# A change to a kernel

A Trainium2 kernel in raw Bass. Each change is traced through the code before it is run; then its result is given, and at the end why.

## The inputs

The reference program's inputs, by name, type and shape:

~~~text
L0_attn_x: float32 [16, 256, 128]
L0_attn_Wq: float32 [128, 128]
L0_attn_Wk: float32 [128, 128]
L0_attn_Wv: float32 [128, 128]
L0_attn_Wbeta: float32 [128, 4]
L0_attn_Wo: float32 [128, 128]
L0_attn_g_norm: float32 [32]
L0_ffn_W_r: float32 [128, 128]
L0_ffn_W_k: float32 [128, 128]
L0_ffn_W_v: float32 [128, 128]
L0_ffn_mu_r: float32 [128]
L0_ffn_mu_k: float32 [128]
L1_attn_Wq: float32 [8, 16, 128, 64]
L1_attn_bq: float32 [8, 16, 64]
L1_attn_Wk: float32 [8, 16, 128, 64]
L1_attn_bk: float32 [8, 16, 64]
L1_attn_Wv: float32 [8, 16, 128, 64]
L1_attn_bv: float32 [8, 16, 64]
L1_attn_Wo: float32 [8, 1024, 128]
L1_attn_bo: float32 [8, 128]
L1_attn_ln1_s: float32 [8, 128]
L1_attn_ln1_b: float32 [8, 128]
L1_attn_W1: float32 [8, 128, 512]
L1_attn_b1: float32 [8, 512]
L1_attn_W2: float32 [8, 512, 128]
L1_attn_b2: float32 [8, 128]
L1_attn_ln2_s: float32 [8, 128]
L1_attn_ln2_b: float32 [8, 128]
L1_ffn_weight: float32 [128, 128]
L1_ffn_ln_gamma: float32 [128]
L1_ffn_ln_beta: float32 [128]
L2_attn_Wq: float32 [128, 128]
L2_attn_bq: float32 [128]
L2_attn_Wk: float32 [128, 128]
L2_attn_bk: float32 [128]
L2_attn_Wv: float32 [128, 128]
L2_attn_bv: float32 [128]
L2_ffn_wi_w: float32 [512, 128]
L2_ffn_wo_w: float32 [128, 512]
L2_ffn_lora_As: float32 [8, 16, 128]
L2_ffn_lora_Bs: float32 [8, 512, 16]
L2_ffn_top_k_indices: int32 [2]
L2_ffn_top_k_values: float32 [2]
L3_attn_Wq: float32 [128, 128]
L3_attn_bq: float32 [128]
L3_attn_Wk: float32 [128, 128]
L3_attn_bk: float32 [128]
L3_attn_Wv: float32 [128, 128]
L3_attn_bv: float32 [128]
L3_attn_Wpos: float32 [128, 128]
L3_attn_Wout: float32 [128, 128]
L3_attn_bout: float32 [128]
L3_attn_u_bias: float32 [16, 8]
L3_attn_v_bias: float32 [16, 8]
L3_attn_ln_gamma: float32 [128]
L3_attn_ln_beta: float32 [128]
L3_ffn_w_gate: float32 [352, 128]
L3_ffn_w_up: float32 [352, 128]
L3_ffn_w_down: float32 [128, 352]
~~~

## The kernel

This version passes the check below. Parts that the changes do not touch are left out, as marked.

~~~python
import math
from contextlib import ExitStack
import concourse.bass as bass
import numpy as np
from concourse import mybir
F32 = mybir.dt.float32
I32 = mybir.dt.int32
BF16 = mybir.dt.bfloat16
ALU = mybir.AluOpType
ACT = mybir.ActivationFunctionType
AX = mybir.AxisListType
P = 128
B, T, D = 16, 256, 128
QT = 4
GT = QT * P
G = B * T // GT
NQ = GT // T
TQ = T // P
# ... lines 19 to 60 left out
class Ev:
    def __init__(self, sem, per=1, credit=0, base=0):
        self.sem, self.per, self.credit, self.base = sem, per, credit, base
    def wait(self, eng, t, k=None):
        eng.wait_ge(self.sem, t * self.per + ((self.per if k is None else k) + self.credit + self.base))
    def wait_free(self, eng, t, k=None):
        eng.wait_ge(self.sem, t * self.per + ((self.per if k is None else k) + self.base))
    def ended(self, groups):
        return self.base + self.credit + groups * self.per
    def grant(self, eng):
        eng.sem_inc(self.sem, self.credit)
class Step:
    def __init__(self, ev, at):
# ... lines 74 to 89 stand in the diff
            if low <= s - lag < high:
                fn(s - lag, (s - lag) % 2)
    opening()
    for layer in range(layers):
        parts = parts_of(layer)
        for s in range(G):
            if s < len(hooks):
                hooks[s](layer)
            slot(parts, s, -G if layer else 0, G)
    for s in range(G, G + 3):
        slot(parts, s, 0, G)
STAGES = ("ffn0", "attn0", "ffn0", "ffn1", "attn1", "ffn1", "ffn2", "attn2", "ffn2", "ffn3", "attn3", "ffn3")
def macaron(nc, A, out, stages=STAGES):
    ctx = ExitStack()
    with ctx:
# ... lines 105 to 109 left out
        evs, after_stage = {}, {"a0": "attn0", "f2": "ffn2"}
        def ev(name, per=1, credit=0, by=None, after=None):
            old = evs.get(after)
            if old:
                e = Ev(old.sem, per, credit, old.ended(G * stages.count(after_stage[after[:2]])) - credit)
# ... lines 115 to 121 left out
        taken = {}
        def stage_memory(stage):
# ... lines 124 to 140 left out
        stats = sb("stats", [P, 2, QT, 6])
# ... lines 142 to 163 left out
        x_written = ev("x_written", credit=2, by="vector")
        ln_stats = ev("ln_stats", per=2)
        ln_rstd = ev("ln_rstd", per=2)
        ln_applied = ev("ln_applied")
        xt_psum = ev("xt_psum", credit=2, by="tensor")
# ... lines 169 to 174 stand in the diff
                return g + n * G
            def stats_dve(g, u):
                if n:
                    x_written.wait(nc.vector, t(g) - G)
                elif isinstance(g, int) and g == 1:
                    nc.vector.wait_ge(loaded, 16)
                for q in range(QT):
                    last = nc.vector.bn_stats(stats[:, u, q, :], tile(g, q))
# ... lines 183 to 185 left out
                for q in range(QT):
                    last = nc.vector.bn_aggr(meanvar[:, u, q, :], stats[:, u, q, :])
                last.then_inc(ln_stats.sem, 1)
            def rstd_pool(g, u):
                ln_stats.wait(nc.gpsimd, t(g))
                apart(nc.gpsimd)
                nc.gpsimd.tensor_scalar(rstd[:, u, :], meanvar[:, u, :, 1], slope, offset, ALU.mult, ALU.add)\
# ... lines 193 to 196 left out
            def apply_dve(g, u):
# ... lines 198 to 209 left out
            def copy_act(g, u):
                xt_psum.wait(nc.scalar, t(g))
# ... lines 212 to 218 stand in the diff
        pos_dram = nc.dram_tensor("pos_dram", (2, 3, P, D), BF16, kind="Internal").ap()
        def gate(eng, n):
            if n:
                return lambda: x_written.wait(eng, n * G - 1)
            return None
# ... lines 224 to 231 left out
        used = set(stages)
        if "ffn0" in used:
            scratch = stage_memory("ffn0")
# ... lines 235 to 255 left out
        def ffn0(n, rep):
            stats_dve, rstd_pool, apply_dve, transpose_pe, copy_act = ln_steps(n, 1e-5)
            def rk_pe(g, u):
# ... lines 259 to 280 left out
            def v_pe(g, u):
# ... lines 282 to 287 left out
            def add_dve(g, u):
# ... lines 289 to 293 left out
                                        ALU.mult).then_inc(f0_mul.sem, 1)
# ... lines 295 to 303 stand in the diff
            w1 = load("w1", [P, P], A["L1_ffn_weight"])
# ... lines 305 to 324 left out
            def ffn1_weights_dve(dve):
                dve.wait_ge(f1_wall, 1)
                steps = [
                    lambda: nc.vector.tensor_scalar(w1s[:, 1:2], bank[:, 5, 2:3], 1.0 / (P * P), None, ALU.mult),
                    lambda: nc.vector.tensor_scalar(w1s[:, 2:3], w1s[:, 1:2], 1e-5, None, ALU.add),
                    lambda: nc.vector.reciprocal(w1s[:, 3:4], w1s[:, 2:3]),
                    lambda: nc.vector.tensor_scalar(w1q[:], w1[:], w1s[:, 3:4], MAGIC, ALU.mult, ALU.add),
# ... lines 332 to 334 left out
                for i, step in enumerate(steps):
                    step().then_inc(f1_wq, 1)
# ... lines 337 to 347 left out
        def ffn1(n, rep):
            stats_dve, rstd_pool, apply_dve, transpose_pe, _ = ln_steps(n, 1e-5, 1e-3)
# ... lines 350 to 376 left out
            def quant_dve(g, u):
# ... lines 378 to 384 left out
            def product_pe(g, u):
                s = g + rep * G
                f1_quant.wait(nc.tensor, s)
                x_written.wait_free(nc.tensor, g + n * G)
# ... lines 389 to 392 left out
            def add_dve(g, u):
                f1_psum.wait(nc.vector, g + rep * G)
                nc.vector.scalar_tensor_tensor(tiles(g), bank[:, 2 + u, :].rearrange("p (q d) -> p q d", q=QT),
                                               f1_s[:, 4:5], tiles(g), ALU.mult, ALU.add)\
                    .then_inc(x_written.sem, 1)
# ... lines 398 to 404 stand in the diff
            programs["scalar"].append(lambda e: over_groups(e, [(0, affine_act)], gate(e, n)))
        FF2, FB2, EXPERTS, RANK = 512, 4, 8, 16
        if "ffn2" in used:
            scratch = stage_memory("ffn2")
# ... lines 409 to 435 left out
            f2_relu0 = ev("f2_relu0", per=FB2)
# ... lines 437 to 462 left out
        def ffn2(n, rep):
            stats_dve, rstd_pool, apply_dve, transpose_pe, copy_act = ln_steps(n, 1e-5)
# ... lines 465 to 474 left out
            def relu_act(g, u):
                s = g + rep * G
                for f in range(FB2):
                    f2_up.wait(nc.scalar, s, f + 1)
                    nc.scalar.activation(f2_a[:, f % 2, :], bank[:, 2 + 2 * (f % 2), :], ACT.Relu)\
                        .then_inc(f2_relu0.sem, 1)
            def relu_dve(g, u):
                s = g + rep * G
                f2_psum.wait_free(nc.vector, s)
                for f in range(FB2):
# ... lines 485 to 488 left out
                    f2_relu0.wait(nc.vector, s, f + 1)
                    nc.vector.scalar_tensor_tensor(f2_h[:, u, f, :], f2_a[:, f % 2, :], topv[:, 0:1],
                                                   f2_b[:, f % 2, :], ALU.mult, ALU.add).then_inc(f2_sum.sem, 1)
            def down_pe(g, u):
                s = g + rep * G
                f2_sum.wait(nc.tensor, s)
                x_written.wait_free(nc.tensor, g + n * G)
# ... lines 496 to 501 left out
            def add_dve(g, u):
# ... lines 503 to 510 stand in the diff
            programs["scalar"].append(lambda e: over_groups(e, [(0, copy_act), (1, relu_act)], gate(e, n)))
# ... lines 512 to 514 left out
        def fp4_steps(src, dst, scale, inv, v, m, nb):
            blocks = lambda a: a.rearrange("p (n k) -> p n k", k=BLOCK)
            spread = lambda a: a.unsqueeze(2).to_broadcast([a.shape[0], nb, BLOCK])
            return [
# ... lines 519 to 525 left out
                lambda: nc.vector.tensor_tensor(v, v, m, ALU.add),
# ... lines 527 to 530 left out
        if "ffn3" in used:
            scratch = stage_memory("ffn3")
# ... lines 533 to 546 left out
            f3_nb = sb("f3_nb", [P, 2, QT])
# ... lines 548 to 557 left out
            f3_upc = scratch("f3_upc", [P, 2, QT, FF3])
            f3_xq = scratch("f3_xq", [P, 2, QT, D])
# ... lines 560 to 566 stand in the diff
            f3_xabs = ev("f3_xabs", after="f2_relu1")
            f3_habs = ev("f3_habs", after="f2_up")
# ... lines 569 to 577 left out
            def ffn3_weights_dve(dve, first, many):
                for j, (w, rows, cols) in list(enumerate(W_JOBS))[first:first + many]:
# ... lines 580 to 583 left out
                    for k, step in enumerate(steps):
                        step().then_inc(f3_wstep, 1)
                        dve.wait_ge(f3_wstep, j * FP4_STEPS + k + 1)
        def ffn3(n, rep):
            stats_dve, rstd_pool, _, _, copy_act = ln_steps(n, 1e-5)
            by_block = lambda a: a.rearrange("p (n k) -> p n k", k=BLOCK)
            spread = lambda a, nb: a.unsqueeze(2).to_broadcast([P, nb, BLOCK])
            def bias_pool(g, u):
                s = g + rep * G
                ln_rstd.wait(nc.gpsimd, g + n * G)
                nc.gpsimd.tensor_tensor(f3_nb[:, u, :], meanvar[:, u, :, 0], rstd[:, u, :], ALU.mult)\
                    .then_inc(f3_bias.sem, 1)
                f3_bias.wait(nc.gpsimd, s, 1)
                apart(nc.gpsimd)
                nc.gpsimd.tensor_scalar(f3_nb[:, u, :], f3_nb[:, u, :], -1.0, None, ALU.mult).then_inc(f3_bias.sem, 1)
            def apply_act(g, u):
                f3_bias.wait(nc.scalar, g + rep * G)
# ... lines 601 to 625 left out
            def x_round_dve(g, u):
# ... lines 627 to 643 left out
            def up_pe(qs):
                def fn(g, u):
                    s = g + rep * G
                    xt_ready.wait(nc.tensor, g + n * G)
                    if n and isinstance(g, int) and g == 0:
                        x_written.wait(nc.tensor, n * G - 1)
# ... lines 650 to 655 left out
            def silu_act(qs):
                def fn(g, u):
                    s = g + rep * G
                    if qs[0] == 0:
                        if n and isinstance(g, int) and g == 0:
                            x_written.wait(nc.scalar, n * G - 1)
# ... lines 662 to 701 left out
            def h_scale_dve(g, u):
# ... lines 703 to 708 left out
            def turn_pe(i):
                r0, rows = F3B[i]
                def fn(g, u):
# ... lines 712 to 714 left out
                    if i == 0:
                        x_written.wait(nc.tensor, g + n * G - 1)
# ... lines 717 to 723 left out
                def fn(g, u):
                    s = g + rep * G
                    if i == 0:
                        f3_psum.wait_free(nc.scalar, s)
                    f3_turned.wait(nc.scalar, s, i + 1)
                    nc.scalar.activation(f3_hT[0:rows, u, i, :], bank[0:rows, 6 + i % 2, :], ACT.Copy)\
                        .then_inc(f3_copied.sem, 1)
# ... lines 731 to 739 left out
                last.then_inc(f3_psum.sem, 1)
            def add_dve(g, u):
# ... lines 742 to 750 stand in the diff
                    (2, turn_pe(2)), (2, down_pe)], gate(e, n)))
            programs["scalar"].append(lambda e: over_groups(
                e, [(2, copy_act), (2, silu_act((0, 1))), (4, copy_h_act(0)), (4, copy_h_act(1)),
                    (2, silu_act((2, 3))), (3, h_abs_act), (4, copy_h_act(2)), (1, x_abs_act), (0, apply_act)]))
        if "attn2" in used:
            scratch = stage_memory("attn2")
# ... lines 757 to 768 left out
            a2_rowr = sb("a2_rowr", [1, 2, P])
# ... lines 770 to 776 stand in the diff
            a2_sum = scratch("a2_sum", [P, 2, QT])
# ... lines 778 to 793 left out
            def rotated(dst, src):
# ... lines 795 to 797 left out
                nc.vector.tensor_tensor(b[:, :, :, 1], a[:, :, :, 1], a[:, :, :, 0], ALU.add).then_inc(a2_wstep, 1)
# ... lines 799 to 814 left out
        def attn2(n, rep):
            stats_dve, rstd_pool, _, _, _ = ln_steps(n, 1e-5)
# ... lines 817 to 820 left out
            def bias_pool(g):
# ... lines 822 to 830 left out
                nc.gpsimd.tensor_scalar(a2_nb[:, u, :], a2_nb[:, u, :], -1.0, None, ALU.mult).then_inc(a2_bias.sem, 1)
# ... lines 832 to 849 left out
            def proj_pe(g):
                u = g % 2
                xt_ready.wait(nc.tensor, g + n * G)
                if g == 0:
                    x_written.wait(nc.tensor, n * G - 1)
# ... lines 855 to 865 left out
            def rope_dve(g):
# ... lines 867 to 869 left out
                for i in range(2):
                    a2_proj.wait(nc.vector, g, i + 1)
                    nc.vector.scalar_tensor_tensor(
# ... lines 873 to 875 left out
                        ALU.add, ALU.mult).then_inc(a2_qkr.sem, 1)
            def values_dve(g):
# ... lines 878 to 880 left out
                nc.vector.tensor_tensor(a2_v[:, g % 3, :, :], bank[:, 4, :].rearrange("p (q d) -> p q d", q=QT),
                                        bv2[:].unsqueeze(1).to_broadcast([P, QT, D]), ALU.add).then_inc(a2_vr.sem, 1)
# ... lines 883 to 895 left out
                def fn(g):
                    a2_s.wait(nc.vector, g, b + 1)
                    if g >= 1:
                        a2_pr.wait(nc.vector, g - 1, b + 1)
                    nc.vector.tensor_reduce(a2_neg[:, b * TQ:(b + 1) * TQ],
                                            bank[:, 5 + b, :].rearrange("p (i t) -> p i t", i=TQ), AX.X, ALU.max,
                                            negate=True).then_inc(a2_negd.sem, 1)
# ... lines 903 to 927 left out
                def fn(g):
                    a2_t.wait(nc.scalar, g, b + 1)
                    if g >= 1:
                        a2_o.wait(nc.scalar, g - 1, b + 1)
                    nc.scalar.activation(a2_pT[:, b, :, :].rearrange("p j t -> p (j t)"), bank[:, 7, :], ACT.Copy)\
                        .then_inc(a2_tc.sem, 1)
                return fn
            def pv_pe(b):
                def fn(g):
                    a2_tc.wait(nc.tensor, g, b + 1)
                    a2_vr.wait(nc.tensor, g)
                    if b == 0:
                        x_written.wait(nc.tensor, g + n * G - 1)
# ... lines 941 to 947 left out
            def inverse_dve(g):
                a2_pr.wait(nc.vector, g)
                if g >= 2:
                    x_written.wait(nc.vector, g + n * G - 2)
                nc.vector.reciprocal(a2_inv[:, g % 2, :], a2_sum[:, g % 2, :]).then_inc(a2_invd.sem, 1)
            def add_dve(g):
                a2_o.wait(nc.vector, g)
                a2_invd.wait(nc.vector, g)
                for q in range(QT):
# ... lines 957 to 970 stand in the diff
                 (1, transpose_pe), (4, pv_pe(1))]))
# ... lines 972 to 975 left out
        if "attn0" in used:
            scratch = stage_memory("attn0")
# ... lines 978 to 1059 left out
        def attn0(n, rep):
            stats_dve, rstd_pool, apply_dve, transpose_pe, copy_act = ln_steps(n, 1e-5)
# ... lines 1062 to 1065 left out
            HEAD_ROWS = range(DK0 - 2, DK0 - 5, -1)
# ... lines 1067 to 1097 left out
            def squares_dve(g):
                a0_kept.wait(nc.vector, g)
                nc.vector.tensor_reduce(a0_rn[:], a0_sq.rearrange("p q (h k) -> p (q h) k", k=DK0),
                                        AX.X, ALU.add).then_inc(a0_ss.sem, 1)
# ... lines 1102 to 1289 left out
                def fn(g):
                    a0_p["x5"].wait(nc.scalar, g, b + 1)
                    src = first_bank(b).rearrange("p (s c) -> p s c", c=64)
                    for j in range(2):
                        last = nc.scalar.activation(a0_X5[blk(2 * j + 1), of_seq(b), blk(j)],
                                                    src[blk(2 * j), :, blk(j)], ACT.Copy)
                    last.then_inc(a0_c["x5"].sem, 1)
# ... lines 1297 to 1309 left out
                def fn(g):
                    a0_p["i21"].wait(nc.scalar, g, b + 1)
                    src = second_bank(b)[:, 0:TQ * H0 * DK0].rearrange("p (s c) -> p s c", c=DK0)
                    nc.scalar.activation(a0_I64[blk(1), of_seq(b), blk(0)], src[0:DK0, :, :], ACT.Copy, scale=-1.0)\
                        .then_inc(a0_c["i21"].sem, 1)
# ... lines 1315 to 1326 left out
                def fn(g):
                    a0_p["it5"].wait(nc.scalar, g, b + 1)
                    src = first_bank(b).rearrange("p (s c) -> p s c", c=64)
                    for j in range(2):
                        last = nc.scalar.activation(a0_It[blk(2 * j), of_seq(b), blk(2 * j + 1)],
                                                    src[blk(j), :, blk(j)], ACT.Copy, scale=-1.0)
                    last.then_inc(a0_c["it5"].sem, 1)
# ... lines 1334 to 1345 left out
                def fn(g):
                    a0_p["x6"].wait(nc.scalar, g, b + 1)
                    src = second_bank(b).rearrange("p (s c) -> p s c", c=64)
                    nc.scalar.activation(a0_X6[64:P, of_seq(b), :], src[0:64, :, :], ACT.Copy)\
                        .then_inc(a0_c["x6"].sem, 1)
                return fn
            def it6_pe(b):
                def fn(g):
                    a0_c["it5"].wait(nc.tensor, g, b + 1)
                    a0_c["x6"].wait(nc.tensor, g, b + 1)
                    for m, i in enumerate(each(b)):
                        last = nc.tensor.matmul(first_bank(b)[0:64, m * 64:(m + 1) * 64], a0_X6[:, i, :],
                                                a0_It[:, i, 64:P], start=True, stop=True)
                    last.then_inc(a0_p["it6"].sem, 1)
                return fn
            def it6_act(b):
                def fn(g):
                    a0_p["it6"].wait(nc.scalar, g, b + 1)
                    src = first_bank(b).rearrange("p (s c) -> p s c", c=64)
                    nc.scalar.activation(a0_It[0:64, of_seq(b), 64:P], src[0:64, :, :], ACT.Copy, scale=-1.0)\
                        .then_inc(a0_c["it6"].sem, 1)
# ... lines 1367 to 1382 left out
                def fn(g):
                    a0_p["e1" if c else "err"].wait(nc.scalar, g, b + 1)
                    if g >= 1 and not c:
                        a0_out.wait(nc.scalar, g - 1)
                    src = first_bank(b) if c else second_bank(b)
                    nc.scalar.activation(a0_err[:, b, c, :], src[:, 0:D], ACT.Copy)\
                        .then_inc(a0_c["e1" if c else "err"].sem, 1)
                return fn
            def state_pe(b):
                def fn(g):
                    a0_c["err"].wait(nc.tensor, g, b + 1)
                    nc.tensor.matmul(first_bank(b)[:, 0:D], a0_k[:, g % 2, b, :], a0_err[:, b, 0, :],
                                     start=True, stop=True).then_inc(a0_p["S"].sem, 1)
                return fn
            def state_act(b):
                def fn(g):
                    a0_p["S"].wait(nc.scalar, g, b + 1)
                    for h in range(H0):
                        last = nc.scalar.activation(a0_S[blk(h), b, blk(h)], first_bank(b)[blk(h), blk(h)], ACT.Copy)
                    last.then_inc(a0_c["S"].sem, 1)
                return fn
            def rest_pe(b):
                def fn(g):
                    q1 = b * TQ + 1
                    a0_c["S"].wait(nc.tensor, g, b + 1)
                    nc.tensor.matmul(second_bank(b)[:, 0:D], a0_T[:, g % 3, 2, q1 * P:(q1 + 1) * P], a0_S[:, b, :],
                                     start=True, stop=False)
                    nc.tensor.matmul(second_bank(b)[:, 0:D], NEG_IDENT, a0_vb[:, g % 2, q1, :],
                                     start=False, stop=True).then_inc(a0_p["r"].sem, 1)
                return fn
            def rest_act(b):
                def fn(g):
                    a0_p["r"].wait(nc.scalar, g, b + 1)
                    nc.scalar.activation(a0_r[:, b, :], second_bank(b)[:, 0:D], ACT.Copy, scale=-1.0)\
                        .then_inc(a0_c["r"].sem, 1)
# ... lines 1418 to 1446 left out
            def square_out_dve(g):
                a0_c["o"].wait(nc.vector, g)
                if g + 2 < G:
                    a0_sub.wait(nc.vector, g + 2, 2 * (DK0 - 2 - HEAD_ROWS[-1]) + 4)
                nc.vector.tensor_tensor(a0_os[:], a0_o[:], a0_o[:], ALU.mult).then_inc(a0_osq.sem, 1)
                a0_osq.wait(nc.vector, g, 1)
                nc.vector.tensor_reduce(a0_orn[:], by_head(a0_os[:]), AX.X, ALU.add).then_inc(a0_osq.sem, 1)
# ... lines 1454 to 1461 left out
            def norm_out_dve(g):
# ... lines 1463 to 1466 left out
            def out_turn_pe(g):
                a0_onorm.wait(nc.tensor, g)
                if g >= 1:
                    x_written.wait(nc.tensor, g - 1 + n * G)
# ... lines 1471 to 1484 left out
            def add_dve(g):
                a0_out.wait(nc.vector, g)
                nc.vector.tensor_tensor(tiles(g), bank[:, 1 - g % 2, :].rearrange("p (q d) -> p q d", q=QT), tiles(g),
                                        ALU.add).then_inc(x_written.sem, 1)
            with_parity = lambda fn: lambda g: fn(g, g % 2)
            def over_slots(parts):
                for s in range(G + 4):
                    for lag, fn in parts:
                        if 0 <= s - lag < G:
                            fn(s - lag)
            def both(step):
# ... lines 1496 to 1501 stand in the diff
                    if i >= 4:
# ... lines 1503 to 1527 left out
            def program_pe(e):
                if n:
                    x_written.wait(e, n * G - 1)
# ... lines 1531 to 1540 left out
            def program_act(e):
                over_slots(
# ... lines 1543 to 1546 left out
                    + [(0, with_parity(copy_act))] + both(lambda b: err_act(b, 1))
                    + [(2, heads_act(0, a0_zq))] + both(o_act))
            def program_dve(e):
                e.wait_ge(consts_loaded, 16 * (len(loads) - FIRST_LOADS))
                attn0_weights_dve(e)
                quantise = lambda first, many: (1, at_first(lambda: ffn3_weights_dve(e, first, many)))
# ... lines 1553 to 1559 stand in the diff
                for a in (a0_Z, a0_It, a0_I02, a0_I64, a0_X5, a0_X6, a0_S):
                    last = nc.gpsimd.memset(a[:], 0.0)
                last.then_inc(a0_zeroed, 1)
            def program_pool(e):
                over_slots([(0, with_parity(rstd_pool)), (0, at_first(clear_pool)), (4, out_pool), (1, unit_pool), (1, values_pool),
# ... lines 1565 to 1573 left out
        if "attn1" in used:
            scratch = stage_memory("attn1")
# ... lines 1576 to 1650 left out
        def attn1(n, rep):
            stats_dve, rstd_pool, apply_dve, transpose_pe, _ = ln_steps(n, 1e-5)
# ... lines 1653 to 1661 left out
            def weights_sync(sp):
# ... lines 1663 to 1683 left out
                if n:
                    x_written.wait(sp, n * G - 1)
# ... lines 1686 to 1696 left out
            def steps(layer):
# ... lines 1698 to 1780 left out
                    def fn(g, u):
                        lns[i]["applied"].wait(nc.tensor, turn(g))
                        for q in range(QT):
                            last = nc.tensor.transpose(bank[:, 0, q * P:(q + 1) * P], a1_xn[:, i, q, :], ident)
                        last.then_inc(lns[i]["back"].sem, 1)
# ... lines 1786 to 1876 left out
                    def fn(g, u):
                        t = turn(g)
                        a1_read["v"].wait(nc.gpsimd, t, i + 1)
                        nc.gpsimd.tensor_tensor(a1_kv[:, i % 4, :], a1_kv[:, i % 4, :], a1_kr[:, i % 4, :],
                                                ALU.mult)\
                            .then_inc(a1_ratio.sem, 1)
# ... lines 1883 to 1895 left out
                def norm_stats_dve(i):
                    def fn(g, u):
# ... lines 1898 to 1901 left out
                        last.then_inc(e["stats"].sem, 1)
                        e["stats"].wait(nc.vector, t, 1)
# ... lines 1904 to 1906 left out
                        last.then_inc(e["stats"].sem, 1)
                    return fn
                def norm_act(i):
                    def fn(g, u):
                        t, e = turn(g), lns[i]
                        e["rstd"].wait(nc.scalar, t)
                        for q in range(QT):
                            last = nc.scalar.activation(a1_xn[:, i, q, :], bank[:, 0, q * P:(q + 1) * P], ACT.Identity,
                                                        scale=a1_rs[:, i, q:q + 1], bias=a1_nm[:, i, q:q + 1])
                        last.then_inc(e["applied"].sem, 1)
# ... lines 1917 to 1938 left out
                def norm_rstd_pool(i):
                    def fn(g, u):
                        t, e = turn(g), lns[i]
                        e["stats"].wait(nc.gpsimd, t)
# ... lines 1943 to 1956 left out
                for w in range(NB1):
# ... lines 1958 to 2002 left out
                    if w == 2 and first_layer:
                        dve.append((-2, stats_dve))
                    if w == 3 and first_layer:
                        dve.append((-2, apply_dve))
# ... lines 2007 to 2012 left out
                    if w == 2 and first_layer:
                        pool.append((-2, rstd_pool))
# ... lines 2015 to 2021 left out
            def fin_pe(g, u):
                a1_f_copied.wait(nc.tensor, g)
                x_written.wait_free(nc.tensor, g + n * G)
                for q in range(QT):
# ... lines 2026 to 2031 stand in the diff
                                        ALU.add).then_inc(x_written.sem, 1)
            def program_pe(e):
                first_turn_pe(0, 0)
                if n:
                    x_written.wait(e, n * G - 1)
                over_layers(e, NL1, lambda layer: steps(layer)[0], NO_HOOKS)
                over_groups(e, [(0, fin_pe)])
            def program_act(e):
                if n:
                    x_written.wait(e, n * G - 1)
# ... lines 2042 to 2081 left out
            def program_dve(e):
                for step in (stats_dve, apply_dve):
                    for g in range(2):
                        step(g, g)
                def bias_qv(layer):
                    if layer:
                        a1_read["q"].wait(e, layer * G - 1)
                        a1_read["v"].wait(e, layer * G - 1)
                    nc.vector.tensor_copy(bq1[:], cols_qk[:, bass.ds((NL1 + layer) * NB1, NB1)])
# ... lines 2091 to 2097 stand in the diff
                over_layers(e, NL1, lambda layer: steps(layer)[3], NO_HOOKS)
                a1_zt.wait(e, NL1 * G - 1)
                over_groups(e, [(0, fin_pool)])
# ... lines 2101 to 2105 left out
        H3, DH3, ST, NS3 = 16, 8, 32, 4
# ... lines 2107 to 2109 left out
        if "attn3" in used:
            scratch = stage_memory("attn3")
            def half_scratch(name, shape):
                return scratch(name, shape[:-1] + [shape[-1] // 2]).bitcast(BF16)
# ... lines 2114 to 2130 left out
            a3_shift = sb("a3_shift", [P, H3])
            shift_row = sb("shift_row", [H3, D])
            shift_rest = sb("shift_rest", [H3, D])
            shift_split = sb("shift_split", [H3, 2, SPLITS, D], BF16)
            wqT3, wkT3, wvT3, woT3 = (sb(f"w3{k}T", [P, P]) for k in ("q", "k", "v", "out"))
            turns += [(w3["q"][:], [(wqT3[:], None)]), (w3["k"][:], [(wkT3[:], SC3)]),
                      (w3["v"][:], [(wvT3[:], None)]), (w3["out"][:], [(woT3[:], None)])]
# ... lines 2138 to 2145 stand in the diff
            a3_pT = scratch("a3_pT", [P, 8, TQ, T])
            a3_ng = scratch("a3_ng", [P, 4, TQ])
            a3_cT = scratch("a3_cT", [P, NQ, NS3, T])
            a3_inv = scratch("a3_inv", [P, TQ, H3])
            a3_cn = scratch("a3_cn", [P, TQ, D])
            a3_cnT = scratch("a3_cnT", [P, T])
            a3_split = half_scratch("a3_split", [P, 2, SPLITS, T])
            a3_rest = scratch("a3_rest", [P, 2, T])
            U3 = H3 * NQ
# ... lines 2155 to 2163 left out
            a3_qk_psum = ev("a3_qk_psum", per=NQ, after="a0_ss")
            a3_v_psum = ev("a3_v_psum", per=NQ, after="a0_rnd")
            a3_x1 = ev("a3_x1", per=2 * NQ, after="a0_proj")
            a3_r1 = ev("a3_r1", per=2 * NQ, after="a0_kept")
            a3_x2 = ev("a3_x2", per=2 * NQ, after="a0_turned")
            a3_x3 = ev("a3_x3", per=2 * NQ, credit=2, by="gpsimd", after="a0_act_step")
            a3_vc = ev("a3_vc", per=NQ, after="a0_unit")
            a3_kept = [ev(f"a3_kept{k}", per=16 * NQ, credit=16, by="vector") for k in range(2)]
            a3_packed = [sem(f"a3_packed{b}") for b in range(NQ)]
            a3_packed_late = [ev(f"a3_packed_late{b}", per=NPK, after=("a0_out", "a0_ocopied")[b]) for b in range(NQ)]
            a3_A = ev("a3_A", per=U3, after="a0_gram")
# ... lines 2175 to 2248 left out
        def attn3(n, rep):
            stats_dve, rstd_pool, apply_dve, transpose_pe, _ = ln_steps(n, 1e-5, 1e-5)
# ... lines 2251 to 2257 left out
            def proj_pe(b):
                def fn(g, u):
                    s = g + rep * G
                    xt_ready.wait(nc.tensor, g + n * G)
# ... lines 2262 to 2268 stand in the diff
                        .then_inc(a3_qk_psum.sem, 1)
                    for j in range(TQ):
# ... lines 2271 to 2277 left out
                def fn(g, u):
                    s = g + rep * G
                    a3_qk_psum.wait(nc.scalar, s, b + 1)
                    for k in ks:
                        a3_kept[k].wait_free(nc.scalar, s, 16 * (b + 1))
                        nc.scalar.activation(a3_split[:, k, 0, :], cols(k), ACT.Identity, bias=b3[:, k:k + 1])\
                            .then_inc(a3_x1.sem, 1)
                return fn
            def rest_dve(b, ks):
                def fn(g, u):
                    s = g + rep * G
                    a3_x1.wait(nc.vector, s, 2 * (b + 1))
                    for k in ks:
                        a3_x3.wait_free(nc.vector, s, 2 * b + k + 1)
                        nc.vector.scalar_tensor_tensor(a3_rest[:, k, :], cols(k), b3[:, k:k + 1], a3_split[:, k, 0, :],
                                                       ALU.add, ALU.subtract).then_inc(a3_r1.sem, 1)
# ... lines 2294 to 2305 left out
            def pack_sync(b):
                def fn(g, u):
                    s = g + rep * G
                    a3_s.wait(nc.sync, s - 1, H3 * (b + 1))
# ... lines 2310 to 2326 left out
            def keys_out_act(b):
                def fn(g, u):
                    s = g + rep * G
                    a3_s.wait(nc.scalar, s - 1, H3 * (b + 1))
                    a3_x3.wait(nc.scalar, s, 2 * b + KK + 1)
                    apart(nc.scalar)
                    nc.scalar.dma_start(packed_dram[b, KK].rearrange("i p t -> p i t"), a3_split[:, KK, :, :])\
                        .then_inc(a3_kept[KK].sem, 16)
                return fn
            def keys_in_act(b):
                def fn(g, u):
                    s = g + rep * G
                    a3_kept[KK].wait(nc.scalar, s, 16 * (b + 1))
                    apart(nc.scalar)
                    packed = a3_qkp[:, b, KK, :, :].rearrange("r h t -> r (h t)")
                    nc.scalar.dma_start(packed[0:KP3], by_split(packed_dram[b, KK], T)).then_inc(a3_packed[b], 16)
                return fn
            def values_act(b):
                def fn(g, u):
                    s = g + rep * G
                    a3_v_psum.wait(nc.scalar, s, b + 1)
                    a3_pv.wait(nc.scalar, s - 1, H3 * (b + 1))
                    nc.scalar.activation(a3_v[:, b, :, :, 0:DH3].rearrange("p q h k -> p (q h) k"),
                                         home(u, b)[:, 0:TQ * D].rearrange("p (n k) -> p n k", k=DH3), ACT.Copy)\
                        .then_inc(a3_vc.sem, 1)
# ... lines 2352 to 2368 left out
                def fn(g, u):
                    s = g + rep * G
                    a3_A.wait(nc.vector, s, w + 1)
                    a3_rot.wait_free(nc.vector, s, w + 1)
                    nc.vector.tensor_tensor(a3_m[:, w % 2, :], bank[:, 4, :], table[:, C_COS:C_COS + 2 * T], ALU.mult)\
                        .then_inc(a3_mul.sem, 1)
                return fn
            def rot_pool(w):
                def fn(g, u):
                    s = g + rep * G
                    a3_mul.wait(nc.gpsimd, s, w + 1)
                    a3_s.wait(nc.gpsimd, s, w - 3)
                    nc.gpsimd.tensor_tensor(a3_R[:, w % 4, :], a3_m[:, w % 2, 0:T], a3_m[:, w % 2, T:2 * T], ALU.add)\
                        .then_inc(a3_rot.sem, 1)
# ... lines 2383 to 2398 left out
                def fn(g, u):
                    s = g + rep * G
                    a3_s.wait(nc.vector, s, w + 1)
                    nc.vector.tensor_reduce(a3_ng[:, w % 4, :], bank[:, 6 + w % 2, :].rearrange("p (i t) -> p i t", i=TQ),
                                            AX.X, ALU.max, negate=True).then_inc(a3_neg.sem, 1)
# ... lines 2404 to 2425 left out
            def copy_act(w):
                def fn(g, u):
                    s = g + rep * G
                    a3_turned.wait(nc.scalar, s, w + 1)
                    a3_pv.wait(nc.scalar, s, w - 7)
                    nc.scalar.activation(a3_pT[:, w % 8, :, :].rearrange("p j t -> p (j t)"), bank[:, 2, :], ACT.Copy)\
                        .then_inc(a3_copied.sem, 1)
# ... lines 2433 to 2451 left out
                def fn(g, u):
                    s = g + rep * G
                    a3_pv.wait(nc.scalar, s, w + 1)
                    nc.scalar.activation(a3_cT[:, b, i, :], bank[:, 3, 0:T], ACT.Copy)\
                        .then_inc(a3_ctx.sem, 1)
# ... lines 2457 to 2490 left out
                def fn(g, u):
                    s = g + rep * G
                    a3_normed.wait(nc.tensor, s, b + 1)
                    for j in range(TQ):
                        last = nc.tensor.transpose(home(u, b, tail=True)[:, j * P:(j + 1) * P], a3_cn[:, j, :], ident)
                    last.then_inc(a3_again.sem, 1)
                return fn
            def again_act(b):
                def fn(g, u):
                    s = g + rep * G
                    a3_again.wait(nc.scalar, s, b + 1)
                    nc.scalar.activation(a3_cnT[:], home(u, b, tail=True)[:, 0:T], ACT.Identity, bias=bcol3[:, 4:5])\
                        .then_inc(a3_acopied.sem, 1)
# ... lines 2504 to 2515 left out
            def add_dve(b):
                def fn(g, u):
                    a3_out.wait(nc.vector, g + rep * G, b + 1)
                    at = x[:, bass.ds(g * QT + b * TQ, TQ), :]
                    nc.vector.tensor_tensor(at, bank[:, 5, 0:T].rearrange("p (q d) -> p q d", q=TQ), at, ALU.add)\
                        .then_inc(x_written.sem if b else a3_half.sem, 1)
# ... lines 2522 to 2525 left out
            for w in range(U3):
# ... lines 2527 to 2549 left out
                if v == 13:
                    dve.append((behind[0], add_dve(behind[1])))
                for at, fn in ((6, stats_dve), (10, apply_dve)):
# ... lines 2553 to 2556 left out
                of(act, copy_act, w - 2)
# ... lines 2558 to 2570 left out
                    pool.append((ahead[0], split_pool(ahead[1], v - 3)))
                if w == 7:
# ... lines 2573 to 2579 stand in the diff
                    last = nc.gpsimd.memset(a3_qkp[64:P, b, QQ, :, :], 1.0)
                last.then_inc(a3_cleared, 1)
                e.wait_ge(a3_cleared, 3 * rep + 2)
                nc.gpsimd.memset(a3_v[:, :, :, :, DH3:DH3 + 1], 1.0).then_inc(a3_cleared, 1)
                over_groups(e, pool)
            def program_act(e):
                e.wait_ge(a3_cleared, 3 * rep + 3)
                e.wait_ge(a3_w, 1)
# ... lines 2588 to 2594 stand in the diff
            def program_sync(e):
                for g in range(G):
# ... lines 2597 to 2603 left out
        emit = {"ffn0": ffn0, "ffn1": ffn1, "ffn2": ffn2, "ffn3": ffn3, "attn2": attn2, "attn3": attn3, "attn0": attn0, "attn1": attn1}
        reps = {}
        for n, name in enumerate(stages):
# ... lines 2607 to 2610 left out
        def grant(eng, name):
            for by, e in grants:
                if by == name:
                    e.grant(eng)
        with nc.Block() as block:
            @block.sync
            def _(sp):
# ... lines 2618 to 2626 left out
                for g in range(G):
                    x_written.wait(sp, (len(stages) - 1) * G + g)
# ... lines 2629 to 2644 left out
            def _(dve):
# ... lines 2646 to 2649 left out
                nc.vector.tensor_scalar(mu1[:], mu[:], -1.0, 1.0, ALU.mult, ALU.add).then_inc(mu1_done, 1)
# ... lines 2651 to 2693 left out
~~~

## The check

Each version is built for the chip and then run in the instruction-level simulator with its race detector on. The run must end, and the outputs must be finite and agree with the reference within bounds. A version can fail by a data race, a semaphore race, a deadlock, NaN or inf, wrong values, a read of memory that it has not written, or a refusal by the build. The simulator fills memory that was never written with NaN and refuses most reads of bytes that still belong to an earlier tile. The race detector takes semaphore waits and drains, with what follows from them, as order. Queue order serves between TensorE's matmuls and transposes, except in the row-tile case below; on another engine it does not order a compute instruction's write after an earlier compute instruction's read, whatever the distance. It also counts as data races, when nothing orders them, two engines on one PSUM bank and 32-partition quadrant, reads included; two matmuls from different row tiles of one tiling mode into one bank and quadrant; and two Pool instructions in which different Q7 cores both read or both write the same 16 partitions, the cores being counted from each operand's start partition. A wait on an engine's compute instruction covers its earlier compute instructions. Most reads of SBUF or PSUM bytes last written under another tensor's name are refused, padding included.

## Change 1, to the kernel above

~~~diff
--- before.py
+++ after.py
@@ -74,16 +74,18 @@
         self.sem, self.ev, self.at = ev.sem, ev, at
     def wait(self, eng, t, b=None):
         self.ev.wait(eng, t, self.at[(b or len(self.at)) - 1])
-def over_groups(eng, parts, gate=None, opening=None):
+def over_groups(eng, parts, gate=None, opening=None, closing=None, gate_at=1):
     most = max(lag for lag, _ in parts)
     if opening:
         opening()
     for s in range(G + most):
-        if s == most and gate:
+        if s == min(gate_at, most) and gate:
             gate()
         for lag, fn in parts:
             if 0 <= s - lag < G:
                 fn(s - lag, (s - lag) % 2)
+        if closing:
+            closing(G + most - 1 - s)
 def over_layers(eng, layers, parts_of, hooks, opening=lambda: None):
     def slot(parts, s, low, high):
         for lag, fn in parts:
@@ -169,6 +171,19 @@
         xt_ready = ev("xt_ready", credit=2, by="scalar")
         def apart(eng):
             eng.sem_inc(passed[eng.engine], 1)
+        begun, early = set(), {}
+        def once(name, n, fn):
+            def step(g, u):
+                if (name, n, g) not in begun:
+                    begun.add((name, n, g))
+                    fn(g, u)
+            early[n, name] = step
+            return step
+        def begin_early(n, name):
+            one_only = name == "apply" and stages[n + 1:n + 2] == ("attn0",)
+            for g in range(1 if one_only else 2):
+                if (n + 1, name) in early:
+                    early[n + 1, name](g, g)
         def ln_steps(n, eps, again=None):
             slope, offset = (1.0, eps) if again is None else (1.0 + again, eps * again)
             def t(g):
@@ -212,7 +227,7 @@
                 nc.scalar.activation(xT[:, u, :, 1:1 + T],
                                      bank[:, u, :].rearrange("p (s t) -> p s t", s=NQ), ACT.Copy)\
                     .then_inc(xt_ready.sem, 1)
-            return stats_dve, rstd_pool, apply_dve, transpose_pe, copy_act
+            return once("stats", n, stats_dve), rstd_pool, once("apply", n, apply_dve), transpose_pe, copy_act
         programs = {"tensor": [], "vector": [], "scalar": [], "gpsimd": [], "sync": []}
         shift_dram = nc.dram_tensor("shift_dram", (2, 3, 16, D), BF16, kind="Internal").ap()
         packed_dram = nc.dram_tensor("packed_dram", (NQ, 2, 3, P, T), BF16, kind="Internal").ap()
@@ -295,9 +310,14 @@
                 f0_mul.wait(nc.vector, s)
                 nc.vector.scalar_tensor_tensor(tiles(g), rv, 0.5, tiles(g), ALU.mult, ALU.add)\
                     .then_inc(x_written.sem, 1)
-            programs["vector"].append(lambda e: over_groups(e, [(0, stats_dve), (1, apply_dve), (4, add_dve)]))
+            def closing(left):
+                if left in (1, 2):
+                    begin_early(n, "stats" if left == 2 else "apply")
+            programs["vector"].append(lambda e: over_groups(e, [(0, stats_dve), (1, apply_dve), (4, add_dve)],
+                                                            closing=closing))
             programs["gpsimd"].append(lambda e: over_groups(e, [(0, rstd_pool)]))
-            programs["tensor"].append(lambda e: over_groups(e, [(0, transpose_pe), (1, rk_pe), (2, v_pe)], gate(e, n)))
+            programs["tensor"].append(lambda e: over_groups(e, [(0, transpose_pe), (1, rk_pe), (2, v_pe)], gate(e, n),
+                                                            gate_at=0))
             programs["scalar"].append(lambda e: over_groups(e, [(0, copy_act), (1, act)], gate(e, n)))
         if "ffn1" in used:
             scratch = stage_memory("ffn1")
@@ -398,7 +418,8 @@
             programs["vector"] += [
                 lambda e: over_groups(e, [(0, stats_dve), (1, apply_dve), (2, max_dve)]),
                 scale_dve,
-                lambda e: over_groups(e, [(0, quant_dve), (2, add_dve)])]
+                lambda e: over_groups(e, [(0, quant_dve), (2, add_dve)],
+                                      closing=lambda left: begin_early(n, "stats") if left == 1 else None)]
             programs["gpsimd"].append(lambda e: over_groups(e, [(0, rstd_pool)]))
             programs["tensor"] += [lambda e: over_groups(e, [(0, transpose_pe)]), scale_pe,
                                    lambda e: over_groups(e, [(0, product_pe)], gate(e, n))]
@@ -503,8 +524,11 @@
                 f2_psum.wait(nc.vector, g + rep * G)
                 nc.vector.scalar_tensor_tensor(tiles(g), bank[:, 6 + u, :].rearrange("p (q d) -> p q d", q=QT),
                                                0.5, tiles(g), ALU.mult, ALU.add).then_inc(x_written.sem, 1)
+            def closing(left):
+                if left in (1, 2):
+                    begin_early(n, "stats" if left == 2 else "apply")
             programs["vector"].append(lambda e: over_groups(
-                e, [(0, stats_dve), (1, apply_dve), (3, relu_dve), (4, add_dve)]))
+                e, [(0, stats_dve), (1, apply_dve), (3, relu_dve), (4, add_dve)], closing=closing))
             programs["gpsimd"].append(lambda e: over_groups(e, [(0, rstd_pool)]))
             programs["tensor"].append(lambda e: over_groups(
                 e, [(0, transpose_pe), (1, up_pe), (2, down_pe)], gate(e, n)))
@@ -560,7 +584,7 @@
             f3_hq = scratch("f3_hq", [P, 2, QT, FF3])
             f3_hT = scratch("f3_hT", [P, 2, len(F3B), GT])
             f3_wstep = sem("f3_wstep")
-            f3_bias = ev("f3_bias", per=2, after="f2_relu0")
+            f3_bias = ev("f3_bias", per=2)
             FP4_MADE = 8
             f3_xstep = ev("f3_xstep", per=FP4_MADE)
             f3_hstep = ev("f3_hstep", per=FP4_MADE)
@@ -742,9 +766,14 @@
                 f3_psum.wait(nc.vector, g + rep * G)
                 nc.vector.scalar_tensor_tensor(tiles(g), bank[:, 7, :].rearrange("p (q d) -> p q d", q=QT),
                                                0.5, tiles(g), ALU.mult, ALU.add).then_inc(x_written.sem, 1)
+            early.pop((n, "apply"))
+            def closing(left):
+                if left == 1:
+                    begin_early(n, "stats")
+                    begin_early(n, "apply")
             programs["vector"].append(lambda e: over_groups(
                 e, [(3, h_product_dve), (0, stats_dve), (3, h_norm_dve), (1, x_norm_dve), (3, h_round_dve),
-                    (1, x_round_dve), (4, add_dve), (3, h_scale_dve)]))
+                    (1, x_round_dve), (4, add_dve), (3, h_scale_dve)], closing=closing))
             programs["gpsimd"].append(lambda e: over_groups(e, [(0, rstd_pool), (0, bias_pool)]))
             programs["tensor"].append(lambda e: over_groups(
                 e, [(0, transpose_pe), (0, up_pe((0, 1))), (2, turn_pe(0)), (2, turn_pe(1)), (0, up_pe((2, 3))),
@@ -770,7 +799,7 @@
             a2_b = sb("a2_b", [P, 2])
             turns += [(wq2[:], [(a2_w[:, 0, :], SC2)]), (wk2a[:], [(a2_w[:, 1, :], None)]),
                       (wv2[:], [(a2_wv[:], None)])]
-            a2_nb = scratch("a2_nb", [P, 2, QT])
+            a2_nb = f3_nb
             a2_qk = scratch("a2_qk", [P, 2, 2, GT])
             a2_v = scratch("a2_v", [P, 3, QT, D])
             a2_neg = scratch("a2_neg", [P, QT])
@@ -957,14 +986,17 @@
                     last = nc.vector.scalar_tensor_tensor(tile(g, q), bank[:, 1, q * D:(q + 1) * D],
                                                           a2_inv[:, g % 2, q:q + 1], tile(g, q), ALU.mult, ALU.add)
                 last.then_inc(x_written.sem, 1)
+            early.pop((n, "apply"))
             def over_slots(parts):
                 for s in range(G + 5):
                     for lag, fn in parts:
                         if 0 <= s - lag < G:
                             fn(s - lag)
+            def begin_next(name):
+                return lambda g: begin_early(n, name) if g == G - 1 else None
             programs["vector"].append(lambda e: over_slots(
                 [(3, max_dve(0)), (3, max_dve(1)), (5, add_dve), (0, first_stats_dve), (2, rope_dve), (2, values_dve),
-                 (3, inverse_dve)]))
+                 (3, inverse_dve), (3, begin_next("stats")), (4, begin_next("apply"))]))
             programs["gpsimd"].append(lambda e: over_slots([(0, bias_pool)]))
             programs["tensor"].append(lambda e: over_slots(
                 [(3, scores_pe(0)), (3, scores_pe(1)), (4, turn_pe(0)), (2, proj_pe), (4, turn_pe(1)), (4, pv_pe(0)),
@@ -1496,6 +1528,8 @@
                 return [(3, step(b)) for b in range(NQ)]
             def at_first(fn):
                 return lambda g: fn() if g == 0 else None
+            def at_last(fn):
+                return lambda g: fn() if g == G - 1 else None
             def turns_pe():
                 nc.tensor.wait_ge(f3_wstep, FP4_STEPS * len(W_JOBS))
                 for i, (src, _) in enumerate(turns[FIRST_TURNS:]):
@@ -1553,7 +1587,8 @@
                 rows = lambda first, last: (2, substitute_dve(range(first, last - 1, -1)))
                 over_slots(
                     [(0, with_parity(stats_dve)), (3, mask_dve), (2, substitute_dve(HEAD_ROWS)), (3, turn_blocks_dve),
-                     (4, square_out_dve), (1, squares_dve), quantise(0, 2), rows(HEAD_ROWS[-1] - 1, 22), (4, norm_out_dve), rows(21, 15),
+                     (4, square_out_dve), (1, squares_dve), quantise(0, 2), rows(HEAD_ROWS[-1] - 1, 22), (4, norm_out_dve),
+                     (4, at_last(lambda: begin_early(n, "stats"))), (4, at_last(lambda: begin_early(n, "apply"))), rows(21, 15),
                      (1, unit_dve), (0, with_parity(apply_dve)), rows(14, 5), quantise(2, 3), (1, diag_dve), quantise(5, 2), (1, at_first(sums_dve)), rows(4, 0), (2, at_first(weights_dve)), (4, add_dve)])
             def clear_pool():
                 x_written.wait(nc.gpsimd, n * G - 1)
@@ -2026,6 +2061,8 @@
                     last = nc.tensor.transpose(bank[:, 2 + u, q * P:(q + 1) * P], a1_fin[:, u, q * P:(q + 1) * P],
                                                ident)
                 last.then_inc(a1_f_turned.sem, 1)
+            def begin_next(name):
+                return lambda g, u: begin_early(n, name) if g == 0 else None
             def fin_dve(g, u):
                 a1_f_turned.wait(nc.vector, g)
                 nc.vector.tensor_tensor(tiles(g), bank[:, 2 + u, :].rearrange("p (q d) -> p q d", q=QT), tiles(g),
@@ -2091,7 +2128,7 @@
                     nc.vector.tensor_copy(bv1[:], cols_v1[:, bass.ds(layer * NB1, NB1)]).then_inc(a1_bias_own, 1)
                     e.wait_ge(a1_bias_own, layer + 1)
                 over_layers(e, NL1, lambda layer: steps(layer)[2], [bias_qv])
-                over_groups(e, [(0, fin_dve)])
+                over_groups(e, [(0, fin_dve), (4, begin_next("stats")), (6, begin_next("apply"))])
             def program_pool(e):
                 for g in range(2):
                     rstd_pool(g, g)
@@ -2138,8 +2175,10 @@
             pos_split = sb("pos_split", [P, 2, SPLITS, D], BF16)
             pos_rest = sb("pos_rest", [P, D])
             a3_pos = sb("a3_pos", [KA3, 2, H3, D], BF16)
-            a3_qkp = half_scratch("a3_qkp", [P, NQ, 2, H3, T])
-            a3_v = scratch("a3_v", [P, NQ, TQ, H3, ST])
+            taken["attn3 cleared"] = taken["ffn3"]
+            cleared = stage_memory("attn3 cleared")
+            a3_qkp = cleared("a3_qkp", [P, NQ, 2, H3, T // 2]).bitcast(BF16)
+            a3_v = cleared("a3_v", [P, NQ, TQ, H3, ST])
             a3_m = scratch("a3_m", [P, 2, 2 * T])
             a3_R = scratch("a3_R", [P, 4, T])
             a3_p = scratch("a3_p", [P, 4, TQ, T])
@@ -2262,7 +2301,7 @@
                     if b:
                         a3_half.wait_free(nc.tensor, s)
                     else:
-                        x_written.wait(nc.tensor, g + n * G - 2)
+                        x_written.wait(nc.tensor, g + n * G - (2 if g else 1))
                     moving = xT[:, u, b, 1:1 + T]
                     nc.tensor.matmul(bank[:, 5, 0:T], wqT3[:], moving, start=True, stop=True)
                     nc.tensor.matmul(bank[:, 5, T:2 * T], wkT3[:], moving, start=True, stop=True)\
@@ -2573,7 +2612,7 @@
                     pool.append((0, rstd_pool))
             def program_pool(e):
                 if n:
-                    x_written.wait(e, n * G - 1)
+                    x_written.wait(e, (n - 1) * G)
                 nc.gpsimd.memset(a3_v[:], 0.0).then_inc(a3_cleared, 1)
                 e.wait_ge(a3_cleared, 3 * rep + 1)
                 for b in range(NQ):
@@ -2588,7 +2627,7 @@
                 over_groups(e, act)
             def program_dve(e):
                 e.wait_ge(a3_w, 1)
-                over_groups(e, dve)
+                over_groups(e, dve, closing=lambda left: begin_early(n, "stats") if left == 1 else None)
             def program_pe(e):
                 e.wait_ge(a3_pos_loaded, 16 * 4)
                 over_groups(e, pe)
~~~

### Trace

**1. Hunks in order.**
- `over_groups`: the gate moves from slot `most` to slot `min(gate_at, most)`; `closing` runs after every slot.
- `once`, `early`, `begin_early`: the next stage's stats and apply run early for groups 0 and 1, or apply for group 0 only if attn0 follows.
- `ln_steps` returns wrapped stats and apply.
- ffn0: closing at left 2 and left 1, PE gate at 0. ffn1: early stats. ffn2: as ffn0, PE gate now at slot 1.
- ffn3: `f3_bias` gets its own semaphore; both early steps at left 1.
- attn2: `a2_nb = f3_nb`; early steps at lags 3 and 4.
- attn0 and attn1: early steps near the end.
- attn3: `a3_qkp` and `a3_v` start at `taken["ffn3"]`; `proj_pe` waits one group more at g = 0; the Pool gate becomes `(n - 1) * G`; early stats at the end.

**2. Constants.** G = 16*256/512 = 8, NQ = 2, TQ = 2. Stage n writes x_written groups 8n to 8n+7. With most = 4 there are 12 slots: left 2 is slot 9, left 1 is slot 10, and the last add is in slot 11.

**3. Can an early stats read x before it is written?** `x_written.wait(nc.vector, t(g) - G)` for g = 0 and 1 asks for the previous stage's groups 0 and 1. In ffn0 and ffn2, slot 9 has already run add(5). In ffn1, left 1 is slot 8, after add(6). In attn1, lag 4 with g = 0 follows fin_dve(4). The VectorE queue has issued each awaited increment earlier, so these waits are met.

**4. Are meanvar and rstd free?** In ffn0 and ffn2, apply(6) and apply(7) are in slots 7 and 8, before the stats of slot 9. The new rstd comes from Pool after `ln_stats.wait`, whose increment follows those reads on VectorE. In ffn3, bias_pool(7) and apply_act(7) come before x_norm_dve(7) of slot 8, and the early stats are in slot 10. That needs x_norm_dve to wait for the ACT result; its wait is in a left-out line.

**5. The early PE gates.** ffn0 at n = 2 waits for t = 15 before its first transpose, so bank 0 or 1, read by attn0's `bank[:, 1 - g % 2, :]`, is not rewritten early. ffn2 at n = 8 transposes group 0 into bank 0, then waits for t = 63 before group 1 uses bank 1. attn2's last add reads bank 1, so that gate covers it. ffn3's up_pe waits for all of the previous stage itself.

**6. f3_nb and f3_bias.** ffn2 now lets Pool run the next bias before ffn2's last add. A scratch `a2_nb` could lie over ffn2 data; `f3_nb = sb(...)` does not. `f3_bias = ev("f3_bias", per=2)` no longer shares f2_relu0, which relu_dve(7) still awaits in slot 10. Its shape [P, 2, QT] equals the old a2_nb. Both operands stay in SBUF, legal for Pool.

**7. attn3's cleared memory.** The gate is now t = 72 at n = 10: stage 8 is complete and ffn3 at n = 9 has written group 0. The two tensors take 32,768 and 8,192 bytes and start past ffn3's share, so memsets beside ffn3 are disjoint from its scratch. Whether attn3's other scratch stays below that start depends on ffn3's size, which the printed lines do not give.

**8. Why one_only for attn0?** Pool's attn0 order is rstd(0), then `at_first(clear_pool)`, which waits for `n * G - 1`, then rstd(1) in slot 1. An early apply(1) would wait for rstd(1), while clear_pool waits for an add behind that apply on VectorE. Limiting it to group 0 breaks that cycle. Does attn3's Pool program also put anything between rstd(0) and rstd(1)?

**9. attn3 Pool order.** The entry gate and memsets pass, being before any new VectorE dependency. `over_groups(e, pool)` then gives slot 0 the lag-0 parts, among them `pool.append((0, rstd_pool))` at w = 7, and `pool.append((ahead[0], split_pool(ahead[1], v - 3)))` where ahead[0] is 0. rstd(1) stands in slot 1.

The value of ahead is left out. The waits indicate it: preparing b = 0 of group s requires `a3_s.wait(..., s - 1, H3 * (b + 1))`, 16 scores of the previous group, so it fits the second half (w from 16) of group s-1's slot. Stats at w = 6, rstd at 7 and apply at 10 of lag 0 leave room for transpose and copy before w = 16 of the same slot. This points to ahead = (0, 0) there, with main work at lag 1. It is an inference; a main lag of 2 is not excluded.

**10. Run of the handover n = 9 to n = 10.** VectorE, ffn3 slot 10: add(6), then stats(0), stats(1), apply(0), apply(1), and only then slot 11's add(7) and attn3's parts. apply(0) gets rstd(0). apply(1) needs rstd(1) from Pool slot 1. Pool in slot 0 stands at split_pool for group 0, b = 0, which makes the third part from `a3_rest`. That comes from rest_dve, on VectorE behind apply(1).

Further, proj_pe(0) now waits for `n * G - 1` = 79, incremented by ffn3's add(7), also behind apply(1). So no projection, no a3_x1 and no a3_r1 arrives. VectorE waits for Pool, and Pool for VectorE. The `("attn0",)` test does not exempt attn3.

**11. Does any other handover close such a cycle?** In attn1, apply starts in slot 6 after fin_dve(6). fin_pe(7) needs group 5 written, which is issued, so fin_pool(7) should finish before ffn1's rstd. attn0's last out_pool comes before norm_out_dve, itself before begin_early. ffn0, ffn1, ffn2 and ffn3 as next stages have only rstd and bias on Pool in the printed lines. attn2's Pool has bias_pool alone. Those handovers close.

**12. Weighing.** The strongest expected fault is the ffn3-to-attn3 handover: early apply(1) against rstd(1) behind the Pool split of group 0. It would hold on every schedule, since both queues issue in order. It rests on ahead being lag 0 in attn3's first slot, which is indicated but not printed. Lesser doubts are the cleared region's overlap and ffn3's ACT writes before ffn2 ends. The forecast is a deadlock, with a real chance of a pass if the preparation stands one slot later.

Verdict before the run: it deadlocks (chance of passing: 45 in 100).

### Result

The version deadlocked.

~~~text
DeadlockException: Deadlock detected!
simulate(): machine quiescent with 21 timeline(s) still parked — deadlock:
  Core 0: DVE waits for PL, PL waits for DVE.
  Core 0: DVE is stuck at I-30754 (EventSemaphore, just before kernel.py:216): ln_rstd (Sem113) is 162 and must be >= 164. PL I-49919 (TensorScalarPtr, kernel.py:207) would add 1, but comes 33 instructions after I-49868, where PL is stuck; 29 more instructions would add to it.
  Core 0: PL is stuck at I-49868 (EventSemaphore, just before kernel.py:2340): a0_kept (Sem169) is 32 and must be >= 33. DVE I-30764 (TensorScalarPtr, kernel.py:2331) would add 1, but comes 7 instructions after I-30754, where DVE is stuck; 31 more instructions would add to it.
  Core 0: ACT is stuck at I-42432 (EventSemaphore, just before kernel.py:2322): a0_ss (Sem170) is 8 and must be >= 9. PE I-11307 (Matmult, kernel.py:2307) would add 1, but comes 1 instruction after I-11306, where PE is stuck; 15 more instructions would add to it.
  Core 0: SP is stuck at I-369 (DMACopy, kernel.py:2350): a0_act_step (Sem190) is 160 and must be >= 161. PL I-49871 (TensorTensor, kernel.py:2342) would add 1, but comes 2 instructions after I-49868, where PL is stuck; 31 mor
~~~

## Trying a fix

Step 10 found it: `ln_rstd` at 162 of 164 is `apply(1)` lacking `rstd(1)`; `a0_kept` at 32 of 33 is `a3_r1`, which `split_pool` awaits. `one_only` must cover attn3 too, which keeps the remaining early work. The message is cut.

~~~diff
--- before.py
+++ after.py
@@ -181,5 +181,5 @@
             return step
         def begin_early(n, name):
-            one_only = name == "apply" and stages[n + 1:n + 2] == ("attn0",)
+            one_only = name == "apply" and stages[n + 1:n + 2] in (("attn0",), ("attn3",))
             for g in range(1 if one_only else 2):
                 if (n + 1, name) in early:
~~~

VectorE now needs only rstd(0) before ffn3's add(7). The count 162 shows that rstd(0) finishes before the blocked split. add(7) then releases proj_pe(0), rest_dve can feed the split, and Pool reaches rstd(1) before attn3's own apply(1). No count or space changes. The remaining risk is a race or overlap in attn3's cleared memory, which the deadlock could have hidden; the left-out sizes leave that open, but a pass is likely. Chance of passing: 86 in 100.

The patched version passed the check.

The pass confirms that both queues now get through the attn3 handover. The patch cures the fault and adds no wait. It gives up the early apply(1) before attn3. That group 0's `rest_dve` stands ahead of attn3's own apply(1) on VectorE rests on left-out lines; the pass bears it out. The forecast's "needs only rstd(0)" is too narrow, since add(7) also has `f3_psum.wait(nc.vector, g + rep * G)`. The patched version was not run on a chip.

## Why change 1 failed

Two queues that issue in order must not each wait for a later instruction of the other. The rule follows from the code's waits and from the Trainium skill, whose PSUM page makes VectorE and GpSimd queues strict FIFO, so a chip would hang too (not run). Before the change apply(1) stood in attn3's own list, and group 0's `rest_dve` must have come ahead of it, since that version passed with the same Pool order; so VectorE could feed Pool first.

The trace in hindsight. The verdict named the real cause. Step 8 asked the deciding question, and step 10 answered it; both hold.

Step 9 had to infer the left-out value of `ahead`. The run bears out what mattered: Pool stops in attn3's preparation of group 0, before rstd(1). Step 11's view that the other handovers go through holds in the simulator, since the patched version passes. Two doubts of step 12, the overlap of the cleared region and ffn3's early ACT writes, stand unchanged in that version and drew no report there.

To carry over. When work of the next stage is hoisted to the end of the previous one on one engine, list for each hoisted group what the partner engine issues before the instruction awaited, and check that none of it needs work behind the hoisted step. An exemption for one stage should be tested against every other stage that can follow.
